# Rescheduling the GpSimd table work and the Vector engine's LightGCN hop loop

A Trainium2 kernel in raw Bass, reviewed for correctness before it was run.

## The reference

~~~python
import numpy as np
import jax
import jax.numpy as jnp
def _softmax(x, axis=-1):
    return jax.nn.softmax(x, axis=axis)
def _gelu(x):
    return jax.nn.gelu(x, approximate=True)
def _silu(x):
    return jax.nn.silu(x)
def _sigmoid(x):
    return jax.nn.sigmoid(x)
def _layernorm(x, axis=-1, eps=1e-05):
    m = jnp.mean(x, axis=axis, keepdims=True)
    v = jnp.var(x, axis=axis, keepdims=True)
    return (x - m) / jnp.sqrt(v + eps)
def _scatter_add(tgt, idx, src, axis=0):
    return tgt.at[idx].add(src)
def _segment_sum(src, seg, n):
    return jax.ops.segment_sum(src, seg, n)
kernel_name = 'mk_gnn_resnorm_d4_gnn_r32_1ccc1c'
def setup_inputs(seed: int=0):
    np.random.seed(seed)
    _w = jnp.asarray
    def _rec_inputs():
        import jax
        import jax.numpy as jnp
        _gk = jax.random.key(seed)
        x = -0.0005121 + 1.001 * jax.random.normal(jax.random.fold_in(_gk, 1), (3125, 64), jnp.float32)
        src = jax.random.randint(jax.random.fold_in(_gk, 2), (100000,), 0, 3125, jnp.int32)
        dst = jax.random.randint(jax.random.fold_in(_gk, 3), (100000,), 0, 3125, jnp.int32)
        _o = jnp.argsort(dst, stable=True)
        src = src[_o]
        dst = dst[_o]
        edge_attr_2 = -0.000414295 + 0.999828 * jax.random.normal(jax.random.fold_in(_gk, 12), (100000, 2), jnp.float32)
        edge_attr_64 = -8.16379e-05 + 0.999858 * jax.random.normal(jax.random.fold_in(_gk, 13), (100000, 64), jnp.float32)
        return (x, src, dst, edge_attr_2, edge_attr_64)
    x, src, dst, edge_attr_2, edge_attr_64 = _rec_inputs()
    def _L0_gnn_setup():
        import jax, jax.numpy as jnp
        import numpy as np
        N = 50000
        EG = 50000
        IN = 64
        OUT = 64
        H = 4
        D = OUT // H
        key = jax.random.key(seed)
        ks = jax.random.split(key, 12)
        s = 1.0 / np.sqrt(IN)
        return {'x': jax.random.normal(ks[0], (N, IN), jnp.float32), 'edge_attr': jax.random.normal(ks[1], (EG, IN), jnp.float32), 'edge_index': jax.random.randint(ks[2], (2, EG), 0, N, jnp.int32), 'Wq': jax.random.uniform(ks[3], (OUT, IN), jnp.float32, -s, s), 'bq': jax.random.uniform(ks[4], (OUT,), jnp.float32, -s, s), 'Wk': jax.random.uniform(ks[5], (OUT, IN), jnp.float32, -s, s), 'bk': jax.random.uniform(ks[6], (OUT,), jnp.float32, -s, s), 'We': jax.random.uniform(ks[7], (OUT, IN), jnp.float32, -s, s), 'be': jax.random.uniform(ks[8], (OUT,), jnp.float32, -s, s), 'Wv': jax.random.uniform(ks[9], (OUT, IN), jnp.float32, -s, s), 'bv': jax.random.uniform(ks[10], (OUT,), jnp.float32, -s, s)}
    _L0_gnn_all = _L0_gnn_setup()
    _L0_gnn_in = {k: v for k, v in _L0_gnn_all.items() if k in ('Wq', 'bq', 'Wk', 'bk', 'We', 'be', 'Wv', 'bv')}
    del _L0_gnn_all
    def _L1_gnn_setup():
        import jax, jax.numpy as jnp
        import numpy as np
        NUM_NODES = 3125
        EMBED_DIM = 64
        NUM_LAYERS = 3
        NUM_EDGES = 100000
        def _lightgcn_embedding(emb, edge_index):
            n = emb.shape[0]
            src, dst = (edge_index[0], edge_index[1])
            deg = jax.ops.segment_sum(jnp.ones(src.shape[0], dtype=emb.dtype), dst, num_segments=n)
            deg_inv_sqrt = jnp.where(deg > 0, jax.lax.rsqrt(jnp.maximum(deg, 1.0)), 0.0)
            w = deg_inv_sqrt[src] * deg_inv_sqrt[dst]
            x = emb
            out = emb
            for _ in range(NUM_LAYERS):
                x = jax.ops.segment_sum(w[:, None] * x[src], dst, num_segments=n)
                out = out + x
            return out / (NUM_LAYERS + 1)
        key = jax.random.key(seed)
        k_emb, k_edge = jax.random.split(key)
        emb = jax.random.normal(k_emb, (NUM_NODES, EMBED_DIM), dtype=jnp.float32) * 0.1
        edge_index = jax.random.randint(k_edge, (2, NUM_EDGES), 0, NUM_NODES, dtype=jnp.int64)
        return {'emb': emb, 'edge_index': edge_index}
    _L1_gnn_all = _L1_gnn_setup()
    _L1_gnn_in = {k: v for k, v in _L1_gnn_all.items() if k in ()}
    del _L1_gnn_all
    def _L2_gnn_setup():
        import jax, jax.numpy as jnp
        import numpy as np
        N_NODES = 3125
        N_EDGES = 100000
        DIM = 64
        key = jax.random.key(seed)
        k1, k2, k3, k4 = jax.random.split(key, 4)
        features = jax.random.normal(k1, (N_NODES, DIM), dtype=jnp.float32)
        attn_w = jax.random.normal(k2, (2 * DIM,), dtype=jnp.float32) / np.sqrt(2 * DIM)
        src = jax.random.randint(k3, (N_EDGES,), 0, N_NODES, dtype=jnp.int32)
        dst = jax.random.randint(k4, (N_EDGES,), 0, N_NODES, dtype=jnp.int32)
        return {'features': features, 'attn_w': attn_w, 'src': src, 'dst': dst}
    _L2_gnn_all = _L2_gnn_setup()
    _L2_gnn_in = {k: v for k, v in _L2_gnn_all.items() if k in ('attn_w',)}
    del _L2_gnn_all
    def _L3_gnn_setup():
        import jax, jax.numpy as jnp
        import numpy as np
        K = 3
        SLOPE = 0.01
        N_NODES = 50000
        N_EDGES = 25000
        D_IN = 64
        D_OUT = 64
        E_DIM = 2
        def _moments(z_e, Wm_list):
            moms = [z_e]
            mu = z_e.mean(axis=0, keepdims=True)
            for k in range(2, K + 1):
                mk = jnp.mean((z_e - mu) ** k, axis=0)
                mk = jnp.sign(mk) * jnp.abs(mk) ** (1.0 / k)
                moms.append(mk @ Wm_list[k - 2].T)
            return moms
        key = jax.random.key(seed)
        ks = jax.random.split(key, 10)
        s = 0.1
        return {'h': jax.random.normal(ks[0], (N_NODES, D_IN), dtype=jnp.float32), 'e': jax.random.normal(ks[1], (N_EDGES, E_DIM), dtype=jnp.float32), 'src': jax.random.randint(ks[2], (N_EDGES,), 0, N_NODES), 'dst': jax.random.randint(ks[3], (N_EDGES,), 0, N_NODES), 'W_fc': jax.random.normal(ks[4], (D_OUT, D_IN), dtype=jnp.float32) * s, 'W_attn': jax.random.normal(ks[5], (1, 2 * D_OUT * K + E_DIM), dtype=jnp.float32) * s, 'W_edge': jax.random.normal(ks[6], (E_DIM, E_DIM), dtype=jnp.float32) * s, 'W_e2n': jax.random.normal(ks[7], (D_OUT, E_DIM), dtype=jnp.float32) * s, 'W_m1': jax.random.normal(ks[8], (D_OUT, D_OUT), dtype=jnp.float32) * s, 'W_m2': jax.random.normal(ks[9], (D_OUT, D_OUT), dtype=jnp.float32) * s}
    _L3_gnn_all = _L3_gnn_setup()
    _L3_gnn_in = {k: v for k, v in _L3_gnn_all.items() if k in ('W_fc', 'W_attn', 'W_edge', 'W_e2n', 'W_m1', 'W_m2')}
    del _L3_gnn_all
    return {'x': x, 'src': src, 'dst': dst, 'edge_attr_2': edge_attr_2, 'edge_attr_64': edge_attr_64, 'L0_gnn_Wq': _L0_gnn_in['Wq'], 'L0_gnn_bq': _L0_gnn_in['bq'], 'L0_gnn_Wk': _L0_gnn_in['Wk'], 'L0_gnn_bk': _L0_gnn_in['bk'], 'L0_gnn_We': _L0_gnn_in['We'], 'L0_gnn_be': _L0_gnn_in['be'], 'L0_gnn_Wv': _L0_gnn_in['Wv'], 'L0_gnn_bv': _L0_gnn_in['bv'], 'L2_gnn_attn_w': _L2_gnn_in['attn_w'], 'L3_gnn_W_fc': _L3_gnn_in['W_fc'], 'L3_gnn_W_attn': _L3_gnn_in['W_attn'], 'L3_gnn_W_edge': _L3_gnn_in['W_edge'], 'L3_gnn_W_e2n': _L3_gnn_in['W_e2n'], 'L3_gnn_W_m1': _L3_gnn_in['W_m1'], 'L3_gnn_W_m2': _L3_gnn_in['W_m2']}
def reference(x, src, dst, edge_attr_2, edge_attr_64, L0_gnn_Wq, L0_gnn_bq, L0_gnn_Wk, L0_gnn_bk, L0_gnn_We, L0_gnn_be, L0_gnn_Wv, L0_gnn_bv, L2_gnn_attn_w, L3_gnn_W_fc, L3_gnn_W_attn, L3_gnn_W_edge, L3_gnn_W_e2n, L3_gnn_W_m1, L3_gnn_W_m2):
    import jax
    import jax.numpy as jnp
    def _L0_gnn_ref(x, edge_attr, edge_index, Wq, bq, Wk, bk, We, be, Wv, bv):
        import jax, jax.numpy as jnp
        import numpy as np
        N = 50000
        EG = 50000
        IN = 64
        OUT = 64
        H = 4
        D = OUT // H
        n = x.shape[0]
        Qh = (x @ Wq.T + bq).reshape(n, H, D)
        Kh = (x @ Wk.T + bk).reshape(n, H, D)
        Vh = (x @ Wv.T + bv).reshape(n, H, D)
        Ee = (edge_attr @ We.T + be).reshape(-1, H, D)
        src = edge_index[0]
        dst = edge_index[1]
        score = (Kh[src] * Qh[dst] * (1.0 / np.sqrt(D)) * Ee).sum(-1)
        score = jnp.exp(jnp.clip(score, -5.0, 5.0))
        msg = Vh[src] * score[..., None]
        wV = jax.ops.segment_sum(msg, dst, num_segments=n)
        return wV.reshape(n, H * D)
    def _L1_gnn_ref(emb, edge_index):
        import jax, jax.numpy as jnp
        import numpy as np
        NUM_NODES = 3125
        EMBED_DIM = 64
        NUM_LAYERS = 3
        NUM_EDGES = 100000
        def _lightgcn_embedding(emb, edge_index):
            n = emb.shape[0]
            src, dst = (edge_index[0], edge_index[1])
            deg = jax.ops.segment_sum(jnp.ones(src.shape[0], dtype=emb.dtype), dst, num_segments=n)
            deg_inv_sqrt = jnp.where(deg > 0, jax.lax.rsqrt(jnp.maximum(deg, 1.0)), 0.0)
            w = deg_inv_sqrt[src] * deg_inv_sqrt[dst]
            x = emb
            out = emb
            for _ in range(NUM_LAYERS):
                x = jax.ops.segment_sum(w[:, None] * x[src], dst, num_segments=n)
                out = out + x
            return out / (NUM_LAYERS + 1)
        return _lightgcn_embedding(emb, edge_index)
    def _L2_gnn_ref(features, attn_w, src, dst):
        import jax, jax.numpy as jnp
        import numpy as np
        N_NODES = 3125
        N_EDGES = 100000
        DIM = 64
        n = features.shape[0]
        d = features.shape[1]
        a_src, a_dst = (attn_w[:d], attn_w[d:])
        s_src = features @ a_src
        s_dst = features @ a_dst
        e = jax.nn.leaky_relu(s_src[src] + s_dst[dst], negative_slope=0.01)
        emax = jax.ops.segment_max(e, dst, num_segments=n)
        ee = jnp.exp(e - emax[dst])
        denom = jax.ops.segment_sum(ee, dst, num_segments=n)
        alpha = ee / denom[dst]
        h = jax.ops.segment_sum(alpha[:, None] * features[src], dst, num_segments=n)
        return jax.nn.elu(h)
    def _L3_gnn_ref(h, e, src, dst, W_fc, W_attn, W_edge, W_e2n, W_m1, W_m2):
        import jax, jax.numpy as jnp
        import numpy as np
        K = 3
        SLOPE = 0.01
        N_NODES = 50000
        N_EDGES = 25000
        D_IN = 64
        D_OUT = 64
        E_DIM = 2
        def _moments(z_e, Wm_list):
            moms = [z_e]
            mu = z_e.mean(axis=0, keepdims=True)
            for k in range(2, K + 1):
                mk = jnp.mean((z_e - mu) ** k, axis=0)
                mk = jnp.sign(mk) * jnp.abs(mk) ** (1.0 / k)
                moms.append(mk @ Wm_list[k - 2].T)
            return moms
        N = h.shape[0]
        D = W_fc.shape[0]
        z = h @ W_fc.T
        z_src = z[src]
        z_dst = z[dst]
        ex = e @ W_edge.T
        wm = [W_m1, W_m2]
        src_m = _moments(z_src, wm)
        dst_m = _moments(z_dst, wm)
        wa = W_attn[0]
        blk = [wa[i * D:(i + 1) * D] for i in range(2 * K)]
        w_e = wa[2 * K * D:]
        a = z_src @ blk[0] + z_dst @ blk[K] + ex @ w_e
        for k in range(1, K):
            a = a + src_m[k] @ blk[k] + dst_m[k] @ blk[K + k]
        att = jnp.where(a > 0, a, SLOPE * a)
        m = jax.ops.segment_max(att, dst, num_segments=N)
        expv = jnp.exp(att - m[dst])
        denom = jax.ops.segment_sum(expv, dst, num_segments=N)
        w = expv / denom[dst]
        ez = ex @ W_e2n.T
        msg = w[:, None] * (z_src + ez)
        return jax.ops.segment_sum(msg, dst, num_segments=N)
    edge_index = jnp.stack([src, dst])
    x = _layernorm(x + _L0_gnn_ref(x, edge_attr_64, edge_index, L0_gnn_Wq, L0_gnn_bq, L0_gnn_Wk, L0_gnn_bk, L0_gnn_We, L0_gnn_be, L0_gnn_Wv, L0_gnn_bv), axis=-1)
    x = _layernorm(x + _L1_gnn_ref(x, edge_index), axis=-1)
    x = _layernorm(x + _L2_gnn_ref(x, L2_gnn_attn_w, src, dst), axis=-1)
    x = _layernorm(x + _L3_gnn_ref(x, edge_attr_2, src, dst, L3_gnn_W_fc, L3_gnn_W_attn, L3_gnn_W_edge, L3_gnn_W_e2n, L3_gnn_W_m1, L3_gnn_W_m2), axis=-1)
    return x
_drawn_inputs = setup_inputs
def setup_inputs(seed=0):
    import zlib
    import numpy as np
    out = dict(_drawn_inputs(seed))
    spreads = {}
    factors = {'edge_attr_2': 8.0,
     'L0_gnn_bq': 5.915,
     'L0_gnn_bk': 5.269,
     'L0_gnn_be': 5.094,
     'L3_gnn_W_edge': 8.0,
     'L3_gnn_W_e2n': 8.0,
     'L3_gnn_W_m1': 8.0,
     'L3_gnn_W_m2': 55.533,
     'L3_gnn_W_attn': 5.152}
    for name, (base, spread) in spreads.items():
        noise = np.random.default_rng([zlib.crc32(name.encode()), seed]).standard_normal(out[name].shape)
        drawn = base * np.exp(spread * noise) if base else spread * noise
        out[name] = jnp.asarray(drawn.astype(out[name].dtype))
    for name, factor in factors.items():
        out[name] = (out[name] * factor).astype(out[name].dtype)
    return out
~~~

## The kernel before

This version passed the check below.

Parts that the change does not touch are left out, as marked.

~~~python
import numpy as np
import concourse.bass as bass
from concourse import mybir
from contextlib import ExitStack, nullcontext
fp32, i32, u8 = mybir.dt.float32, mybir.dt.int32, mybir.dt.uint8
i8 = mybir.dt.int8
bf16, fp16, fp8 = mybir.dt.bfloat16, mybir.dt.float16, mybir.dt.float8e4
ALU, ACT, AX = mybir.AluOpType, mybir.ActivationFunctionType, mybir.AxisListType
P = 128
N, D, E = 3125, 64, 100000
H, DH = 4, 16
NT = -(-N // P)
NP = NT * P
NL = N - (NT - 1) * P
C = 8
ST = P * C
G = -(-E // ST)
PL = (E - (G - 1) * ST) // C
W = 64
TB = -(-(G * C) // P)
TE = E // P
GT = 2
GG = C // GT
WC = 14
KC = NT * WC
DIV = -(-(1 << 16) // WC)
RS = 4
NS = 2
IT = G // NS
BF = 3
NONE = 1.0e6
TL = G * C
UT = 16
TW = 6
QT, QW = 4, 20
UW = 88
KH = NT * TW
ND = 24
NU = -(-TL // UT)
LAST = -(-E // P) - (NU - 1) * UT
SLOTS = 7
LOW_RING = 8
PS = 4
MISS = 2 * UT + UT // QT
SPREAD = 60.0
EA_AT = 96
FEW = 1.0e5
EDGE = 2.0
FP8_ONE = EDGE * 2.0 ** -9
HOP_SCALE = 4096.0
U_SPREAD = 20.0
V_DEPTH = 60.0
C_SCALE = 4096.0
FAR = -1.0e30
LOW = -1.0e20
EPS = 1e-5
RT = 7
KW = 5 * P
NK = NP // KW
MT = 4
assert G % NS == 0 and (E - (G - 1) * ST) % C == 0
def build(nc, x, src, dst, edge_attr_2, edge_attr_64, Wq, bq, Wk, bk, We, be, Wv, bv,
          attn_w, W_fc, W_attn, W_edge, W_e2n, W_m1, W_m2, out):
    ctx = ExitStack()
    with ctx:
        def sb(name, shape, dt=fp32):
            return ctx.enter_context(nc.sbuf_tensor(name, shape, dt))
        def sem(name):
            return ctx.enter_context(nc.semaphore(name))
        def dram(name, shape, dt=fp32):
            return nc.dram_tensor(name, shape, dt, kind="Internal").ap()
        def short_sem(name):
            return nc.alloc_semaphore(name=name)
# ... lines 74 to 150 left out
        bank = [ctx.enter_context(nc.psum_tensor(f"bank{i}", [P, 512], fp32)) for i in range(8)]
# ... lines 152 to 155 left out
        def sb(name, shape, dt=fp32):
            return holder[0].enter_context(nc.sbuf_tensor(name, shape, dt))
# ... lines 158 to 210 left out
        with nc.Block() as block:
# ... lines 212 to 251 left out
            def _(act):
# ... lines 253 to 268 left out
                for k, ts in enumerate(MM0):
                    act.wait_ge(s_done, k + 1)
                    ps = bank[5 + k % 2][:, 0:len(ts) * 3 * D].rearrange("p (t n) -> p t n", n=3 * D)
                    nc.scalar.activation(tab[:, ts[0]:ts[-1] + 1, :], ps[:, :, 0:2 * D], ACT.Copy)
                    nc.scalar.activation(qt[:, ts[0]:ts[-1] + 1, :], ps[:, :, 2 * D:3 * D], ACT.Copy).then_inc(s_taken, 1)
                by_tile = "(t p) f -> p t f"
                act.wait_ge(s_taken, len(MM0))
                act.dma_start(q_tab[0:NP, :].rearrange(by_tile, p=P), qt[:, :, :]).then_inc(s_stored, 16)
                act.wait_ge(s_ones, 1)
                act.dma_start(q_tab[NP:NP + W, :], tmp[0:W, 0, :]).then_inc(s_stored, 16)
                nc.scalar.activation(lo_rows.rearrange("p (k e) -> p k e", k=TB), lo_f, ACT.Copy)
                act.drain()
# ... lines 281 to 419 left out
        holder[0] = counting
        def store_table(tag, pairs, way=lambda eng: nullcontext(), beside=None):
            stored = sem(f"{tag}_stored")
            with nc.Block() as block:
# ... lines 424 to 759 left out
        norms = []
        def layernorm(tag, before, after, replicate=None, beside=None):
            norms.append(tag)
            nth = len(norms)
            aux_in, aux_ok = (sem(f"{tag}_aux_in"), sem(f"{tag}_aux")) if replicate is not None else (None, None)
            with nc.Block() as block:
                @block.vector
                def _(dve):
# ... lines 768 to 783 left out
                    dve.drain()
                    nc.vector.tensor_tensor(xrow[:, :, :], tmp[:, :, :], bc(stat[:, 1, :], 2, D), ALU.mult)
                    dve.drain()
                    after(dve)
                @block.scalar
                def _(act):
                    if replicate is not None:
                        replicate[1](act, aux_in, aux_ok)
                    act.wait_ge(var_ok, nth)
                    nc.scalar.activation(stat[:, 0, :], stat[:, 3, :], ACT.Sqrt).then_inc(std_ok, 1)
                    if beside is not None:
                        beside["act"](act)
                @block.tensor
                def _(pe):
                    if replicate is not None:
                        replicate[0](pe, aux_in, aux_ok)
                    if beside is not None:
                        beside["pe"](pe)
                @block.sync
                def _(sp):
                    if beside is not None:
                        beside["sp"](sp)
                @block.gpsimd
                def _(pool):
                    if beside is not None:
                        beside["pool"](pool)
        worst, worst_t = short_sem("worst_ready"), short_sem("worst_turned")
        count8 = count[:, :, :].bitcast(fp8)
        bits = bits_u8[:, :].bitcast(i32)
        def many(eng):
            return eng.value_load(flag_i[0:1, 0:1], min_val=0, max_val=1)
# ... lines 815 to 819 left out
        parts_new = sb("parts_new", [P, NT, 2, D], fp16)
        dis_one = sb("dis_one", [P, NT])
        g_lo, g_hi = sb("g_lo", [P, G, C]), sb("g_hi", [P, G, C])
        g_lo_hot, g_hi_hot = sb("g_lo_hot", [P, C, P], fp16), sb("g_hi_hot", [P, C, NT], fp16)
        e_ea, e_c, e_low = sb("e_ea", [P, TL, 2]), sb("e_c", [P, TL]), sb("e_low", [P, TL])
        e_rows = sb("e_rows", [P, TB, P])
        first_i = sb("first_i", [NU, UT], i32)
        offsets_i = sb("offsets_i", [NU, MISS + 1], i32)
        marks = sb("marks", [NU, 8, UT])
        held_ok = sb("held_ok", [NU, MISS])
        passed_hots = sb("passed_hots", [NU, UT, NT - 1])
        start_col, high_col, high_hot = sb("start_col", [P, TB]), sb("high_col", [P, TB]), sb("high_hot", [P, TB, NT])
        w_e_rep, wedge_rep, e2nT = sb("w_e_rep", [2, P]), sb("wedge_rep", [2, 2, P]), sb("e2nT", [2, D])
        e_lo, e_hi = (t[:, :, :].rearrange("p g c -> p (g c)") for t in (g_lo, g_hi))
        e_dst = dst_rel[:, :, :].rearrange("p g c -> p (g c)")
        e_start = edge_scratch[:, :, :].rearrange("p g c -> p (g c)")
        e_rel, e_src = (g_edge[:, 2 * i:2 * i + 2, :, :].rearrange("p a c f -> p (a c f)")[:, 0:TL] for i in range(2))
        e_key = hot[:, :, :].rearrange("p c n -> p (c n)")[:, 0:ND * UT]
        late = acc[:, NP // 4:NP + W]
        ea_rows = late[:, 0:TB * 2 * P].rearrange("p (k e c) -> p k e c", k=TB, c=2)
        e_dh = late[:, 0:TL * TW // 2].bitcast(bf16).rearrange("p (t w) -> p t w", w=TW)
        rows_i = e_rows[:, :, :].bitcast(i32)
        read_back(D + 1)
        def l0_before(dve, aux_in, aux_ok):
            nc.vector.tensor_tensor(xrow[:, :, :], xrow[:, :, :], rows[:, :, 0:D], ALU.add)
            nc.vector.tensor_copy(in_deg[:, :], rows[:, :, D])
            dve.drain()
            nc.vector.tensor_scalar(dis[:, :], in_deg[:, :], 1.0, None, ALU.max)
            dve.drain().then_inc(aux_in, 1)
            dve.wait_ge(aux_ok, 1)
            nc.vector.reciprocal(dis[:, :], small[:, 0:NT])
            nc.vector.tensor_scalar(stat[:, 0, :], in_deg[:, :], 1.0, None, ALU.min)
            dve.drain()
            nc.vector.tensor_tensor(dis[:, :], dis[:, :], stat[:, 0, :], ALU.mult)
        def l0_after(dve):
            nc.vector.tensor_scalar(stat[:, 0, :], dis[:, :], HOP_SCALE, None, ALU.mult)
            dve.drain()
            nc.vector.tensor_tensor(qt[:, :, :], xrow[:, :, :], bc(stat[:, 0, :], 2, D), ALU.mult)
            split(dve, parts, qt[:, :, :], tmp[:, :, :])
            nc.vector.tensor_copy(total[:, :, :], xrow[:, :, :])
        def root_degree(act, aux_in, aux_ok):
            act.wait_ge(aux_in, 1)
            nc.scalar.activation(small[:, 0:NT], dis[:, :], ACT.Sqrt).then_inc(aux_ok, 1)
        def split(dve, into, of, rest):
            dve.drain()
# ... lines 865 to 870 left out
        twins = wcat[0:D, 0:2 * D].rearrange("d (k f) -> d k f", k=2)
        t_ready, t_in, t_edges, t_rows, t_ea, t_marks = (short_sem(f"t_{n}") for n in ("ready", "first", "edges", "rows", "ea", "marks"))
        f_in, f_out, f_rep, f_e2n, ea_up, ea_down = (short_sem(f"t_{n}") for n in ("fold_in", "folded", "fold_reps", "fold_e2n", "ea_turned", "ea_copied"))
        ea_groups = [(c, ks) for c in range(2) for ks in (range(0, 4), range(4, TB))]
        def fold_sp(sp):
            head = (TB - 1) * P
            full = TE - head
# ... lines 878 to 883 left out
            sp.dma_start(ea_rows[full:full + 1, TB - 1, 0:E - TE * P, :], edge_attr_2[TE * P:E, :].rearrange("(a e) c -> a e c", a=1)).then_inc(t_ea, 16)
            sp.dma_start(e_dst, edge_tab[2]).then_inc(t_edges, 16)
            sp.dma_start(e_hi, edge_tab[1]).then_inc(t_edges, 16)
            sp.dma_start(e_lo, edge_tab[0]).then_inc(t_edges, 16)
            sp.dma_start(rows_i[:, 0:TB - 1, :], dst[0:head * P].rearrange("(k r e) -> r k e", r=P, e=P)).then_inc(t_rows, 16)
            sp.dma_start(rows_i[0:full, TB - 1, :], dst[head * P:TE * P].rearrange("(r e) -> r e", e=P)).then_inc(t_rows, 16)
            sp.dma_start(rows_i[full:full + 1, TB - 1, 0:E - TE * P], dst[TE * P:E].rearrange("(a e) -> a e", a=1)).then_inc(t_rows, 16)
        def fold_pe(pe):
            twice = wrow[:, 3:5, :].rearrange("d a f -> d (a f)")
            pe.wait_ge(f_in, 1)
# ... lines 894 to 908 left out
        def fold_early(act, aux_in, aux_ok):
# ... lines 910 to 912 left out
            nc.scalar.activation(wedge_rep[:, 1, :], wedge[:, 1:2].to_broadcast([2, P]), ACT.Copy).then_inc(f_in, 1)
            act.wait_ge(f_out, 1)
            nc.scalar.activation(e2nT[:, :], bank[5][0:2, 0:D], ACT.Copy).then_inc(f_rep, 1)
            nc.scalar.activation(edge_w[:, :], bank[5][:, D:D + 2], ACT.Copy)
            nc.scalar.activation(wfcT[:, 0:D], bank[4][:, 0:D], ACT.Copy)
            nc.scalar.activation(wfcT[:, D:D + 2], bank[4][:, D:D + 6].rearrange("p (a b) -> p a b", b=3)[:, :, 0], ACT.Copy)
            for k in range(2):
                nc.scalar.activation(twins[:, k, :], ident[0:D, 0:D], ACT.Copy)
                half = slice(k * D, (k + 1) * D)
                nc.scalar.activation(wmv[half, :], bank[4][half, D + 6:D + 12].rearrange("p (a b) -> p a b", b=3)[:, :, 1 + k], ACT.Copy)
        def fold_act(act):
            act.wait_ge(f_e2n, 1)
            nc.scalar.activation(e2n_rep[:, :, :], bank[3][:, 0:2 * D].rearrange("p (k f) -> p k f", k=2), ACT.Copy)
            for n, (c, ks) in enumerate(ea_groups):
                act.wait_ge(ea_up, n + 1)
                into = e_ea[:, ks[0] * P:min((ks[-1] + 1) * P, TL), c]
                nc.scalar.activation(into, bank[6 + n % 2][:, 0:into.shape[1]], ACT.Copy).then_inc(ea_down, 1)
        first, start_t, high_s, low_s, in_quad, in_unit, held = (marks[:, i, :] for i in range(7))
        quad_first, quad_last, quad_in_unit = (marks[:, 7, 4 * i:4 * i + UT // QT] for i in range(3))
        def by_quad(ap):
            return ap.rearrange("u (q t) -> u q t", t=QT)
        def marks_pool(pool):
            nc.gpsimd.memset(first_i[:, :], N - 1)
            nc.gpsimd.memset(rows_i[:, TB - 1, :], int(NONE))
            nc.gpsimd.memset(ea_rows[:, TB - 1, :, :], 0.0)
            nc.gpsimd.memset(high_hot[:, TB - 1, :], 0.0)
            pool.drain().then_inc(t_ready, 1)
            pool.wait_ge(t_in, 32)
            nc.gpsimd.tensor_copy(first, first_i[:, :])
            pool.drain()
            nc.gpsimd.tensor_copy(quad_first, by_quad(first)[:, :, 0])
            pool.drain()
            nc.gpsimd.tensor_scalar(quad_last, quad_first, float(QW - TW), None, ALU.add)
            nc.gpsimd.tensor_tensor(quad_in_unit, quad_first, first[:, 0:1].to_broadcast([NU, UT // QT]), ALU.subtract)
            pool.drain()
            nc.gpsimd.tensor_tensor(by_quad(held), by_quad(first), bc(quad_last, 2, QT), ALU.subtract)
            pool.drain()
            nc.gpsimd.tensor_scalar(held, held, 0.0, None, ALU.min)
            pool.drain()
            nc.gpsimd.tensor_tensor(by_quad(start_t), by_quad(held), bc(quad_last, 2, QT), ALU.add)
            pool.drain()
            nc.gpsimd.tensor_scalar(low_s, start_t, 1.0 / P, None, ALU.mult)
            nc.gpsimd.tensor_tensor(by_quad(in_quad), by_quad(start_t), bc(quad_first, 2, QT), ALU.subtract)
            nc.gpsimd.tensor_tensor(in_unit, start_t, first[:, 0:1].to_broadcast([NU, UT]), ALU.subtract)
            pool.drain()
            nc.gpsimd.tensor_tensor(passed_hots[:, :, :], bc(low_s, 2, NT - 1), bc(iota[0:NU, 1:NT], 1, UT), ALU.subtract)
            pool.drain()
            nc.gpsimd.tensor_scalar(passed_hots[:, :, :], passed_hots[:, :, :], 0.0, None, ALU.is_ge)
            pool.drain()
            nc.gpsimd.tensor_copy(high_s, passed_hots[:, :, 0])
            for h in range(1, NT - 1):
                pool.drain()
                nc.gpsimd.tensor_tensor(high_s, high_s, passed_hots[:, :, h], ALU.add)
            pool.drain()
            nc.gpsimd.tensor_tensor(low_s, low_s, high_s, ALU.subtract)
            pool.drain()
            nc.gpsimd.tensor_scalar(low_s, low_s, float(P), None, ALU.mult)
            at = 0
            for of, most in ((in_quad, QW - TW), (in_unit, UW - TW), (quad_in_unit, UW - QW)):
                n = of.shape[1]
                nc.gpsimd.tensor_scalar(held[:, 0:n], of, float(most), 0.0, ALU.min, ALU.max)
                pool.drain()
                nc.gpsimd.tensor_copy(offsets_i[:, at:at + n], held[:, 0:n])
                nc.gpsimd.tensor_tensor(held_ok[:, at:at + n], of, held[:, 0:n], ALU.subtract)
                pool.drain()
                at += n
            nc.gpsimd.tensor_scalar(held_ok[:, :], held_ok[:, :], 0.0, None, ALU.is_equal)
            nc.gpsimd.tensor_copy(offsets_i[:, at:at + 1], first[:, 0:1])
            pool.drain().then_inc(t_marks, 1)
        layernorm("l0", l0_before, l0_after, (lambda pe, a, b: None, fold_early),
                  beside=dict(pe=fold_pe, act=fold_act, sp=fold_sp, pool=marks_pool))
        t_stored, t_start, t_made, t_kept = (short_sem(f"t_{n}") for n in ("marks_stored", "starts", "made", "tables_kept"))
        HG = [range(t, min(t + 2, NT)) for t in range(0, NT, 2)]
        both = (parts, parts_new)
        x_ok, agg_ok, agg_used = short_sem("hop_rows"), short_sem("hop_sum"), short_sem("hop_sum_used")
        nc.clear_and_free_semaphores(loop_sems)
        with nc.Block() as block:
            @block.sync
            def _(sp):
                head = (TB - 1) * P
                sp.wait_ge(t_marks, 1)
                for i, t in enumerate((start_t, low_s, high_s)):
                    sp.dma_start(start_tab[i].rearrange("(u t) -> u t", t=UT), t).then_inc(t_stored, 16)
                sp.wait_ge(t_stored, 48)
                sp.dma_start(e_start, start_tab[0].rearrange("(a t) -> a t", a=1).to_broadcast([P, TL])).then_inc(t_start, 16)
                sp.dma_start(e_low[:, :], start_tab[1].rearrange("(a t) -> a t", a=1).to_broadcast([P, TL])).then_inc(t_start, 16)
                for into, i in ((start_col, 0), (high_col, 2)):
                    sp.dma_start(into[:, 0:TB - 1], start_tab[i, 0:head].rearrange("(k r) -> r k", r=P), allow_slow_non_contiguous=True).then_inc(t_start, 16)
                    sp.dma_start(into[0:TL - head, TB - 1:TB], start_tab[i, head:TL].rearrange("(r a) -> r a", a=1), allow_slow_non_contiguous=True).then_inc(t_start, 16)
                at = 0
                for size, n in ((TL, UT), (TL, UT), (TL // QT, UT // QT), (NU, 1)):
                    col = at // TL * UT if at < 2 * TL else 2 * UT if n > 1 else MISS
                    sp.dma_start(offset_tab[at:at + size].rearrange("(u t) -> u t", t=n), offsets_i[:, col:col + n]).then_inc(t_kept, 16)
                    at += size
                sp.dma_start(held_tab, held_ok[:, :]).then_inc(t_kept, 16)
                sp.dma_start(ea_tab, e_ea[:, :, :].rearrange("p t c -> p (t c)")).then_inc(t_kept, 16)
                for n, (table, of) in enumerate(((l3_tab[0], e_rel), (rows_tab, e_rows[:, :, :].rearrange("p k e -> p (k e)")), (l3_tab[3], e_low[:, :]),
                                                 (high_tab, high_hot[:, :, :].rearrange("p k h -> p (k h)")), (l3_tab[1], e_src), (l3_tab[2], e_c[:, :]),
                                                 (key_tab, e_key), (dh_tab, e_dh.rearrange("p t w -> p (t w)")))):
                    sp.wait_ge(t_made, n + 1)
                    sp.dma_start(table, of).then_inc(t_kept, 16)
                sp.wait_ge(t_kept, 16 * 14)
            @block.gpsimd
            def _(pool):
                pool.wait_ge(t_start, 16 * 6)
                pool.wait_ge(t_edges, 48)
                pool.wait_ge(t_rows, 48)
                nc.gpsimd.tensor_tensor(e_rel, e_dst, e_start, ALU.subtract).then_inc(t_made, 1)
                for k in range(TB):
                    of = slice(0, min(P, TL - k * P))
                    last = nc.gpsimd.tensor_scalar(e_rows[of, k, :], rows_i[of, k, :], start_col[of, k:k + 1], None, ALU.subtract)
                last.then_inc(t_made, 1)
                nc.gpsimd.tensor_scalar(e_low[:, :], e_low[:, :], iota_col[:, :], None, ALU.is_equal).then_inc(t_made, 1)
                for k in range(TB):
                    of = slice(0, min(P, TL - k * P))
                    last = nc.gpsimd.tensor_scalar(high_hot[of, k, :], iota[of, 0:NT], high_col[of, k:k + 1], None, ALU.is_equal)
                last.then_inc(t_made, 1)
                pool.drain()
                nc.gpsimd.tensor_scalar(e_src, e_hi, float(P), None, ALU.mult)
                nc.gpsimd.tensor_scalar(e_c[:, :], e_ea[:, :, 0], edge_w[:, 0:1], None, ALU.mult)
                nc.gpsimd.tensor_scalar(e_start, e_ea[:, :, 1], edge_w[:, 1:2], None, ALU.mult)
                nc.gpsimd.tensor_scalar(e_key, e_hi[:, 0:ND * UT], float(TW), None, ALU.mult)
                pool.drain()
                nc.gpsimd.tensor_tensor(e_src, e_src, e_lo, ALU.add)
                nc.gpsimd.tensor_tensor(e_c[:, :], e_c[:, :], e_start, ALU.add)
                nc.gpsimd.tensor_tensor(e_key, e_key, e_rel[:, 0:ND * UT], ALU.add)
                pool.drain()
                nc.gpsimd.tensor_scalar(e_start, e_src, float(N - 1), None, ALU.min)
                pool.drain()
                nc.gpsimd.tensor_copy(e_src.bitcast(i32), e_start)
                pool.drain().then_inc(t_made, 3)
                for w in range(TW):
                    last = nc.gpsimd.tensor_scalar(e_dh[:, :, w], e_rel, float(w), None, ALU.is_equal)
                last.then_inc(t_made, 1)
            @block.scalar
            def _(act):
                spilt = acc[:, 0:NP // 4].bitcast(u8)
                for h in range(NT):
                    act.drain()
                    nc.scalar.activation(spilt, count[:, h, 0:NP], ACT.Copy, scale=1.0 / EDGE, accum_out=out_deg[:, h:h + 1])
            @block.tensor
            def _(pe):
                pe.wait_ge(x_ok, 1)
                for k in range(3):
                    for q, ts in enumerate(HG):
                        m = k * len(HG) + q
                        if m >= 4:
                            pe.wait_ge(agg_used, m - 3)
                        for i, t in enumerate(ts):
                            for h in range(NT):
                                if k > 0 and m % len(HG) == 0 and i == 0 and h % 2 == 0:
                                    pe.wait_ge(x_ok, 1 + (k - 1) * len(HG) + h // 2 + 1)
                                last = nc.tensor.matmul(bank[m % 4][:, i * 2 * D:(i + 1) * 2 * D], count8[:, h, t * P:(t + 1) * P],
                                                        both[k % 2][:, h, :, :].rearrange("p k f -> p (k f)"), start=h == 0, stop=h == NT - 1)
                        last.then_inc(agg_ok, 1)
                        if k == 2 and q == 1:
                            pe.wait_ge(worst, 1)
                            nc.tensor.transpose(bank[7][0:1, 0:P], small[:, 0:1], ident[:, :]).then_inc(worst_t, 1)
            @block.vector
            def _(dve):
                def join(h):
                    if h == 1:
                        nc.vector.tensor_tensor(bits, count[:, 0, 0:NP].bitcast(i32), count[:, 1, 0:NP].bitcast(i32), ALU.bitwise_or)
                    else:
                        nc.vector.tensor_tensor(bits, bits, count[:, h, 0:NP].bitcast(i32), ALU.bitwise_or)
                    if h == NT - 1:
                        dve.drain()
                        nc.vector.tensor_reduce(small[:, 0:1], bits_u8[:, :], AX.X, ALU.max)
                        dve.drain().then_inc(worst, 1)
                nc.vector.tensor_scalar(dis_one[:, :], dis[:, :], 1.0 / FP8_ONE, None, ALU.mult)
                dve.drain().then_inc(x_ok, 1)
                joined = 0
                for k in range(3):
                    for q, ts in enumerate(HG):
                        m = k * len(HG) + q
                        w = slice(ts[0], ts[-1] + 1)
                        dve.wait_ge(agg_ok, m + 1)
                        nc.vector.tensor_reduce(tmp[:, w, :], bank[m % 4][:, 0:len(ts) * 2 * D].rearrange("p (t k f) -> p t f k", k=2, f=D),
                                                AX.X, ALU.add).then_inc(agg_used, 1)
                        dve.drain()
                        nc.vector.tensor_tensor(rows[:, w, 0:D], tmp[:, w, :], bc(dis_one[:, w], 2, D), ALU.mult)
                        dve.drain()
                        if k < 2:
                            into = both[(k + 1) % 2][:, w, :, :]
                            nc.vector.tensor_tensor(qt[:, w, :], rows[:, w, 0:D], bc(dis[:, w], 2, D), ALU.mult)
                            dve.drain()
                            nc.vector.tensor_copy(into[:, :, 0, :], qt[:, w, :])
                            dve.drain()
                            nc.vector.tensor_tensor(into[:, :, 1, :], qt[:, w, :], into[:, :, 0, :], ALU.subtract).then_inc(x_ok, 1)
                        nc.vector.scalar_tensor_tensor(total[:, w, :], rows[:, w, 0:D], 1.0 / HOP_SCALE, total[:, w, :], ALU.mult, ALU.add)
                        if k < 2 and q < len(HG) - 1:
                            joined += 1
                            join(joined)
                assert joined == NT - 1
                dve.wait_ge(worst_t, 1)
                nc.vector.tensor_reduce(sweeps_f[:, 0:1], bank[7][0:1, 0:P], AX.X, ALU.max)
                dve.drain()
                nc.vector.tensor_scalar(flag_i[:, 0:1], sweeps_f[:, 0:1], 16.0, None, ALU.is_ge)
        def sweep_pool(pool, table, width, into, idx_in, rows_in, slot_free, cleared, k=0):
            nj = sweeps(pool)
            with pool.Fori(k * nj, (k + 1) * nj) as j:
                with pool.Fori(0, IT) as it:
                    for s in range(NS):
                        pool.wait_ge(idx_in[s], (j * IT + it + 1) * 16)
                        pass_on(pool)
                        for c in range(C):
                            nc.gpsimd.indirect_dma_start(
                                into[:, s, c, 0:width], None, table, bass.IndirectOffsetOnAxis(ap=idx[:, s, c:c + 1], axis=0)
                            ).then_inc(rows_in[s], 16)
                forget_rows(pool, rows_in, slot_free, cleared, (j + 1) * G + NS)
        def sweep_loads(sp, begun, slot_free, idx_in, k=0):
            nj = sweeps(sp)
# ... lines 1125 to 1140 left out
        with nc.Block() as block:
            @block.sync
            def _(sp):
                with sp.If(many(sp) > 0):
                    sp.dma_start(g_lo[:, :, :].rearrange("p g c -> p (g c)"), edge_tab[0]).then_inc(gl_in, 16)
                    sp.dma_start(g_hi[:, :, :].rearrange("p g c -> p (g c)"), edge_tab[1]).then_inc(gl_in, 16)
                    for k in range(3):
                        sp.wait_ge(scaled, k + 1)
                        sp.dma_start(hop_tab[k].rearrange(by_tile, p=P), qt[:, :, :]).then_inc(stored, 16)
                        sp.wait_ge(stored, 16 * (k + 1))
                        sweep_loads(sp, begun, slot_free, idx_in, k)
# ... lines 1152 to 1158 left out
            def _(dve):
                with dve.If(many(dve) > 0):
                    nc.vector.tensor_scalar(stat[:, 0, :], dis[:, :], HOP_SCALE, None, ALU.mult)
                    dve.drain()
                    nc.vector.tensor_tensor(qt[:, :, :], xrow[:, :, :], bc(stat[:, 0, :], 2, D), ALU.mult)
                    nc.vector.tensor_copy(total[:, :, :], xrow[:, :, :])
                    dve.drain().then_inc(scaled, 1)
                    dve.wait_ge(gl_in, 32)
# ... lines 1167 to 1176 left out
                    nj = sweeps(dve)
                    dve.sem_inc(slot_free, NS)
                    dve.sem_inc(cleared, 1)
                    for k in range(3):
                        reset_windows(dve)
# ... lines 1182 to 1195 left out
                        for q in range(-(-NT // RT)):
                            ts = range(q * RT, min((q + 1) * RT, NT))
                            dve.wait_ge(turned, k * 4 + q + 1)
                            nc.vector.tensor_tensor(tmp[:, ts[0]:ts[-1] + 1, :], bank[q][:, 0:len(ts) * D].rearrange("p (t m) -> p t m", m=D),
                                                    bc(dis[:, ts[0]:ts[-1] + 1], 2, D), ALU.mult)
                        dve.drain()
                        nc.vector.scalar_tensor_tensor(total[:, :, :], tmp[:, :, :], 1.0 / HOP_SCALE, total[:, :, :], ALU.mult, ALU.add)
                        nc.vector.tensor_tensor(qt[:, :, :], tmp[:, :, :], bc(dis[:, :], 2, D), ALU.mult)
                        dve.drain().then_inc(scaled, 1)
            @block.tensor
# ... lines 1206 to 1231 left out
        def l1_before(dve, aux_in, aux_ok):
            nc.vector.tensor_scalar(total[:, :, :], total[:, :, :], 0.25, None, ALU.mult)
            dve.drain()
            nc.vector.tensor_tensor(xrow[:, :, :], xrow[:, :, :], total[:, :, :], ALU.add)
        hopping.close()
        early.close()
# ... lines 1238 to 1257 left out
        layernorm("l1", l1_before, lambda dve: None)
        def attention(tag, table, M, edge_features, way=lambda eng: nullcontext(), prepare=(lambda eng: None,) * 3):
            begun, slot_free, cleared = sem(f"{tag}_begun"), sem(f"{tag}_free"), sem(f"{tag}_cleared")
            idx_in, rows_in = [sem(f"{tag}_idx{s}") for s in range(RS)], [sem(f"{tag}_rows{s}") for s in range(RS)]
# ... lines 1262 to 1421 left out
        EV = 8
# ... lines 1423 to 1425 left out
        SPANS = [range(0, 7), range(7, 13), range(13, 19), range(19, NT)]
        MS = max(len(ts) for ts in SPANS) * P
        MR = 7
# ... lines 1429 to 1431 left out
        diag = work_diag = ctx.enter_context(nc.sbuf_tensor("diag", [P, 2, MT, P], fp32))
# ... lines 1433 to 1507 left out
        SR = 4
# ... lines 1509 to 1512 left out
        with nc.Block() as block:
# ... lines 1514 to 1546 left out
            def _(pool):
                with pool.If(apart(pool) < 1):
# ... lines 1549 to 1560 left out
                    for t in range(NT):
# ... lines 1562 to 1568 left out
                        pool.drain()
                        nc.gpsimd.tensor_tensor(rows[:, t, 0:W1], raw[:, s, 0, :], raw[:, s, 3, :], ALU.add).then_inc(raw_used, 1)
                    pool.drain()
                    nc.gpsimd.tensor_copy(rows[:, :, D + 1], rows[:, :, D])
# ... lines 1573 to 1599 left out
        general = lambda eng: eng.If(apart(eng) > 0)
        nc.clear_and_free_semaphores([t_ready, t_in, t_edges, t_rows, t_ea, t_marks, f_in, f_out, f_rep, f_e2n, ea_up, ea_down, t_stored, t_start, t_made, t_kept,
                                      x_ok, agg_ok, agg_used, worst, worst_t, gl_in, gl_ok, gl_used, gl_done, scaled])
        with nc.Block() as block:
# ... lines 1604 to 1629 left out
        def l2_exp(act, aux_in, aux_ok):
            act.wait_ge(aux_in, 1)
            nc.scalar.activation(total[:, :, :], total[:, :, :], ACT.Exp).then_inc(aux_ok, 1)
        def l2_after(dve):
            nc.vector.memset(root_of[0:D, :], 1.0 / 2.0)
# ... lines 1635 to 1645 left out
        TD = ND * UT
# ... lines 1647 to 1665 left out
        PR = 14
# ... lines 1667 to 1702 left out
        offsets = ctx.enter_context(nc.sbuf_tensor("offsets", [1, 2 * TL + TL // QT + NU], i32))
# ... lines 1704 to 1712 left out
        def tables_sp(sp):
            sp.dma_start(src_i[:, TD:TL], l3_tab[1][:, TD:TL].bitcast(i32)).then_inc(src_in, 16)
            sp.dma_start(low_hot, l3_tab[3]).then_inc(v_in, 16)
            sp.dma_start(high_hots.rearrange("p k h -> p (k h)"), high_tab).then_inc(v_in, 16)
            sp.dma_start(rel_r.rearrange("p k e -> p (k e)"), rows_tab).then_inc(v_in, 16)
            sp.dma_start(c_t, l3_tab[2]).then_inc(terms_in, 16)
            sp.dma_start(offsets[:, :], offset_tab.rearrange("(a n) -> a n", a=1)).then_inc(loop_in, 16)
            sp.dma_start(hi_t, edge_tab[1][:, 0:TD]).then_inc(loop_in, 16)
# ... lines 1721 to 1723 left out
            sp.dma_start(ea_t.rearrange("p t c -> p (t c)"), ea_tab).then_inc(loop_in, 16)
            sp.dma_start(rel_t, l3_tab[0]).then_inc(loop_in, 16)
            sp.dma_start(held_row, held_tab).then_inc(loop_in, 16)
        def shifts_pool(pool):
# ... lines 1728 to 1734 left out
        NPU = NU - ND
# ... lines 1736 to 1750 left out
        CHECK_AT = 3
# ... lines 1752 to 1760 left out
        XP = [range(j, min(j + 4, -(-NT // 2))) for j in range(0, -(-NT // 2), 4)]
        ZG = [range(0, 14, 2), range(1, 14, 2), range(15, NT, 2), range(14, NT, 2)]
        z_bank = (4, 6, 7, 5)
        WG = [range(k, min(k + 3, TB)) for k in range(0, TB, 3)]
        HALF = [slice(0, 13), slice(13, NT)]
# ... lines 1766 to 1785 left out
        with nc.Block() as block:
# ... lines 1787 to 1811 left out
            def _(dve):
# ... lines 1813 to 1860 left out
                def share(k, w):
                    n = k * TW + w
                    of = slice(0, min(P, TL - k * P))
                    if n >= PR:
                        dve.wait_ge(share_used, n - PR + 1)
                    nc.vector.tensor_scalar(shares[of, n % PR, :], rel_r[of, k, :], float(w), windows[of, k, w:w + 1], ALU.is_equal, ALU.mult).then_inc(share_ok, 1)
                for k in range(3):
                    for w in range(TW):
# ... lines 1869 to 2326 left out
        ME = EA_AT + 2
# ... lines 2328 to 2333 left out
        with nc.Block() as block:
# ... lines 2335 to 2342 left out
            def _(dve):
# ... lines 2344 to 2366 left out
                for w in halves:
                    nc.vector.tensor_tensor(tmp[:, w, :], xrow[:, w, :], bc(stat[:, 1, w], 2, D), ALU.subtract).then_inc(shift_ok, 1)
                for k, w in enumerate(halves):
                    dve.wait_ge(square_ok, k + 1)
# ... lines 2371 to 2377 left out
                for w in halves:
                    nc.vector.tensor_tensor(xrow[:, w, :], tmp[:, w, :], bc(stat[:, 1, w], 2, D), ALU.mult).then_inc(out_ok, 1)
            @block.scalar
            def _(act):
                for k, w in enumerate(halves):
                    act.wait_ge(shift_ok, k + 1)
                    nc.scalar.activation(xrow[:, w, :], tmp[:, w, :], ACT.Square).then_inc(square_ok, 1)
                act.wait_ge(var3, 1)
                nc.scalar.activation(stat[:, 0, :], stat[:, 3, :], ACT.Sqrt).then_inc(std3, 1)
                act.wait_ge(out_ok, 1)
                act.dma_start(out[0:2 * RT * P, :].rearrange(by_tile, p=P), xrow[:, 0:2 * RT, :]).then_inc(stored, 16)
# ... lines 2389 to 2395 left out
_INS = ["x", "src", "dst", "edge_attr_2", "edge_attr_64", "L0_gnn_Wq", "L0_gnn_bq", "L0_gnn_Wk", "L0_gnn_bk",
        "L0_gnn_We", "L0_gnn_be", "L0_gnn_Wv", "L0_gnn_bv", "L2_gnn_attn_w", "L3_gnn_W_fc", "L3_gnn_W_attn",
        "L3_gnn_W_edge", "L3_gnn_W_e2n", "L3_gnn_W_m1", "L3_gnn_W_m2"]
def kernel(**inputs):
# ... lines 2400 to 2403 left out
    for name in _INS:
        a = np.ascontiguousarray(inputs[name])
        arrays[f"in_{name}"] = a
        args.append(nc.dram_tensor(f"in_{name}", a.shape, mybir.dt.from_np(a.dtype), kind="ExternalInput").ap())
    out = nc.dram_tensor("out_0", (N, D), fp32, kind="ExternalOutput").ap()
# ... lines 2409 to 2411 left out
~~~

## The change

The change takes the chain that computes window marks out of the first layernorm's block and runs it on GpSimd at the head of the hop block. The work there that needs no window starts (`e_src`, `e_c`, the product part of `e_key`) is pulled forward, so it overlaps the round trip of the marks through DRAM. On the Vector engine the per-hop scaling uses precomputed factors `dis_two` and `dis_sum`, which removes the `rows` intermediate and one drain per step. The OR over count rows that finds the largest edge count is redistributed: fewer joins in the first two hops, whose results feed PE, and more in the last hop.

~~~diff
--- before.py
+++ after.py
@@ -930,14 +930,15 @@
         first, start_t, high_s, low_s, in_quad, in_unit, held = (marks[:, i, :] for i in range(7))
         quad_first, quad_last, quad_in_unit = (marks[:, 7, 4 * i:4 * i + UT // QT] for i in range(3))
         def by_quad(ap):
             return ap.rearrange("u (q t) -> u q t", t=QT)
-        def marks_pool(pool):
+        def clear_pool(pool):
             nc.gpsimd.memset(first_i[:, :], N - 1)
             nc.gpsimd.memset(rows_i[:, TB - 1, :], int(NONE))
             nc.gpsimd.memset(ea_rows[:, TB - 1, :, :], 0.0)
             nc.gpsimd.memset(high_hot[:, TB - 1, :], 0.0)
             pool.drain().then_inc(t_ready, 1)
+        def marks_pool(pool):
             pool.wait_ge(t_in, 32)
             nc.gpsimd.tensor_copy(first, first_i[:, :])
             pool.drain()
             nc.gpsimd.tensor_copy(quad_first, by_quad(first)[:, :, 0])
@@ -979,12 +980,13 @@
             nc.gpsimd.tensor_scalar(held_ok[:, :], held_ok[:, :], 0.0, None, ALU.is_equal)
             nc.gpsimd.tensor_copy(offsets_i[:, at:at + 1], first[:, 0:1])
             pool.drain().then_inc(t_marks, 1)
         layernorm("l0", l0_before, l0_after, (lambda pe, a, b: None, fold_early),
-                  beside=dict(pe=fold_pe, act=fold_act, sp=fold_sp, pool=marks_pool))
+                  beside=dict(pe=fold_pe, act=fold_act, sp=fold_sp, pool=clear_pool))
         t_stored, t_start, t_made, t_kept = (short_sem(f"t_{n}") for n in ("marks_stored", "starts", "made", "tables_kept"))
         HG = [range(t, min(t + 2, NT)) for t in range(0, NT, 2)]
         both = (parts, parts_new)
+        dis_two, dis_sum = stat[:, 2, :], stat[:, 3, :]
         x_ok, agg_ok, agg_used = short_sem("hop_rows"), short_sem("hop_sum"), short_sem("hop_sum_used")
         nc.clear_and_free_semaphores(loop_sems)
         with nc.Block() as block:
             @block.sync
@@ -1005,18 +1007,32 @@
                     sp.dma_start(offset_tab[at:at + size].rearrange("(u t) -> u t", t=n), offsets_i[:, col:col + n]).then_inc(t_kept, 16)
                     at += size
                 sp.dma_start(held_tab, held_ok[:, :]).then_inc(t_kept, 16)
                 sp.dma_start(ea_tab, e_ea[:, :, :].rearrange("p t c -> p (t c)")).then_inc(t_kept, 16)
-                for n, (table, of) in enumerate(((l3_tab[0], e_rel), (rows_tab, e_rows[:, :, :].rearrange("p k e -> p (k e)")), (l3_tab[3], e_low[:, :]),
-                                                 (high_tab, high_hot[:, :, :].rearrange("p k h -> p (k h)")), (l3_tab[1], e_src), (l3_tab[2], e_c[:, :]),
+                for n, (table, of) in enumerate(((l3_tab[1], e_src), (l3_tab[2], e_c[:, :]),
+                                                 (l3_tab[0], e_rel), (rows_tab, e_rows[:, :, :].rearrange("p k e -> p (k e)")), (l3_tab[3], e_low[:, :]),
+                                                 (high_tab, high_hot[:, :, :].rearrange("p k h -> p (k h)")),
                                                  (key_tab, e_key), (dh_tab, e_dh.rearrange("p t w -> p (t w)")))):
                     sp.wait_ge(t_made, n + 1)
                     sp.dma_start(table, of).then_inc(t_kept, 16)
                 sp.wait_ge(t_kept, 16 * 14)
             @block.gpsimd
             def _(pool):
+                marks_pool(pool)
+                pool.wait_ge(t_edges, 48)
+                nc.gpsimd.tensor_scalar(e_src, e_hi, float(P), None, ALU.mult)
+                nc.gpsimd.tensor_scalar(e_c[:, :], e_ea[:, :, 0], edge_w[:, 0:1], None, ALU.mult)
+                nc.gpsimd.tensor_scalar(e_rel, e_ea[:, :, 1], edge_w[:, 1:2], None, ALU.mult)
+                nc.gpsimd.tensor_scalar(e_key, e_hi[:, 0:ND * UT], float(TW), None, ALU.mult)
+                pool.drain()
+                nc.gpsimd.tensor_tensor(e_src, e_src, e_lo, ALU.add)
+                nc.gpsimd.tensor_tensor(e_c[:, :], e_c[:, :], e_rel, ALU.add)
+                pool.drain()
+                nc.gpsimd.tensor_scalar(e_rel, e_src, float(N - 1), None, ALU.min)
+                pool.drain()
+                nc.gpsimd.tensor_copy(e_src.bitcast(i32), e_rel)
+                pool.drain().then_inc(t_made, 2)
                 pool.wait_ge(t_start, 16 * 6)
-                pool.wait_ge(t_edges, 48)
                 pool.wait_ge(t_rows, 48)
                 nc.gpsimd.tensor_tensor(e_rel, e_dst, e_start, ALU.subtract).then_inc(t_made, 1)
                 for k in range(TB):
                     of = slice(0, min(P, TL - k * P))
@@ -1027,21 +1043,9 @@
                     of = slice(0, min(P, TL - k * P))
                     last = nc.gpsimd.tensor_scalar(high_hot[of, k, :], iota[of, 0:NT], high_col[of, k:k + 1], None, ALU.is_equal)
                 last.then_inc(t_made, 1)
                 pool.drain()
-                nc.gpsimd.tensor_scalar(e_src, e_hi, float(P), None, ALU.mult)
-                nc.gpsimd.tensor_scalar(e_c[:, :], e_ea[:, :, 0], edge_w[:, 0:1], None, ALU.mult)
-                nc.gpsimd.tensor_scalar(e_start, e_ea[:, :, 1], edge_w[:, 1:2], None, ALU.mult)
-                nc.gpsimd.tensor_scalar(e_key, e_hi[:, 0:ND * UT], float(TW), None, ALU.mult)
-                pool.drain()
-                nc.gpsimd.tensor_tensor(e_src, e_src, e_lo, ALU.add)
-                nc.gpsimd.tensor_tensor(e_c[:, :], e_c[:, :], e_start, ALU.add)
-                nc.gpsimd.tensor_tensor(e_key, e_key, e_rel[:, 0:ND * UT], ALU.add)
-                pool.drain()
-                nc.gpsimd.tensor_scalar(e_start, e_src, float(N - 1), None, ALU.min)
-                pool.drain()
-                nc.gpsimd.tensor_copy(e_src.bitcast(i32), e_start)
-                pool.drain().then_inc(t_made, 3)
+                nc.gpsimd.tensor_tensor(e_key, e_key, e_rel[:, 0:ND * UT], ALU.add).then_inc(t_made, 1)
                 for w in range(TW):
                     last = nc.gpsimd.tensor_scalar(e_dh[:, :, w], e_rel, float(w), None, ALU.is_equal)
                 last.then_inc(t_made, 1)
             @block.scalar
@@ -1064,9 +1068,9 @@
                                     pe.wait_ge(x_ok, 1 + (k - 1) * len(HG) + h // 2 + 1)
                                 last = nc.tensor.matmul(bank[m % 4][:, i * 2 * D:(i + 1) * 2 * D], count8[:, h, t * P:(t + 1) * P],
                                                         both[k % 2][:, h, :, :].rearrange("p k f -> p (k f)"), start=h == 0, stop=h == NT - 1)
                         last.then_inc(agg_ok, 1)
-                        if k == 2 and q == 1:
+                        if k == 2 and q == 9:
                             pe.wait_ge(worst, 1)
                             nc.tensor.transpose(bank[7][0:1, 0:P], small[:, 0:1], ident[:, :]).then_inc(worst_t, 1)
             @block.vector
             def _(dve):
@@ -1078,10 +1082,14 @@
                     if h == NT - 1:
                         dve.drain()
                         nc.vector.tensor_reduce(small[:, 0:1], bits_u8[:, :], AX.X, ALU.max)
                         dve.drain().then_inc(worst, 1)
+                dve.sem_inc(x_ok, 1)
                 nc.vector.tensor_scalar(dis_one[:, :], dis[:, :], 1.0 / FP8_ONE, None, ALU.mult)
-                dve.drain().then_inc(x_ok, 1)
+                dve.drain()
+                nc.vector.tensor_tensor(dis_two, dis_one[:, :], dis[:, :], ALU.mult)
+                nc.vector.tensor_scalar(dis_sum, dis_one[:, :], 1.0 / HOP_SCALE, None, ALU.mult)
+                dve.drain()
                 joined = 0
                 for k in range(3):
                     for q, ts in enumerate(HG):
                         m = k * len(HG) + q
@@ -1089,19 +1097,18 @@
                         dve.wait_ge(agg_ok, m + 1)
                         nc.vector.tensor_reduce(tmp[:, w, :], bank[m % 4][:, 0:len(ts) * 2 * D].rearrange("p (t k f) -> p t f k", k=2, f=D),
                                                 AX.X, ALU.add).then_inc(agg_used, 1)
                         dve.drain()
-                        nc.vector.tensor_tensor(rows[:, w, 0:D], tmp[:, w, :], bc(dis_one[:, w], 2, D), ALU.mult)
-                        dve.drain()
                         if k < 2:
                             into = both[(k + 1) % 2][:, w, :, :]
-                            nc.vector.tensor_tensor(qt[:, w, :], rows[:, w, 0:D], bc(dis[:, w], 2, D), ALU.mult)
+                            nc.vector.tensor_tensor(qt[:, w, :], tmp[:, w, :], bc(dis_two[:, w], 2, D), ALU.mult)
                             dve.drain()
                             nc.vector.tensor_copy(into[:, :, 0, :], qt[:, w, :])
                             dve.drain()
                             nc.vector.tensor_tensor(into[:, :, 1, :], qt[:, w, :], into[:, :, 0, :], ALU.subtract).then_inc(x_ok, 1)
-                        nc.vector.scalar_tensor_tensor(total[:, w, :], rows[:, w, 0:D], 1.0 / HOP_SCALE, total[:, w, :], ALU.mult, ALU.add)
-                        if k < 2 and q < len(HG) - 1:
+                        for t in ts:
+                            nc.vector.scalar_tensor_tensor(total[:, t, :], tmp[:, t, :], dis_sum[:, t:t + 1], total[:, t, :], ALU.mult, ALU.add)
+                        for _ in range(0 if q >= 12 or k < 2 and q % 2 or k == 2 and q >= 6 else 1 if k < 2 else 2):
                             joined += 1
                             join(joined)
                 assert joined == NT - 1
                 dve.wait_ge(worst_t, 1)
~~~

## The check

The check is the build for the chip, then a run in the instruction-level simulator with its race detector on. The run must end, and the outputs must be finite and agree with the reference within bounds. The ways it can end:

A. it passes
B. a data race: two accesses to the same memory (SBUF, PSUM or DRAM) that nothing orders, a PSUM bank conflict among them
C. a semaphore race: a wait that different increments can meet, or an increment or clear that is not ordered with a wait and can change what the wait sees
D. deadlock or hang: instructions wait on each other for ever, whether the build finds the cycle, the simulator stops, or the run times out
E. NaN or inf turns up in an output or on the way
F. wrong values: finite, but they differ from the reference by more than the check allows
G. a read of memory that was never written or still holds another tile's data, or an access out of bounds
H. the build refuses the kernel: no space, an operand or instruction that the hardware rules do not allow, or a check of the builder such as low-precision accumulation
I. the chip stops the program with an error

## The review, before the run

**Table stores, `t_made` and `t_kept`.** The increments are now 2 (the drain after the `e_src` cast), then 1 each for `e_rel`, `e_rows`, `e_low`, `high_hot`, `e_key` and `e_dh`, which makes 8. The reordered SP list waits for 1..8 in exactly that order. `t_kept` is 4+1+1+8 = 14 DMAs, matching `16 * 14`. Safe.

**GpSimd scratch.** `e_rel` replaces `e_start` as scratch, so the SP broadcast into `e_start` can land while Pool works. Each reuse of `e_rel` (product, clamped source, final difference) has a `pool.drain()` before it. SP reads `e_rel` only at `t_made` 3. `e_key` gets its `e_rel` term after a drain. `e_hi` and `e_lo` are read after `pool.wait_ge(t_edges, 48)`, which covers three DMAs. Safe.

**Moved marks.** `clear_pool` still raises `t_ready` in the layernorm block, so the loads are not starved. `marks_pool` waits for `t_in` 32, and SP waits for `t_marks`. Pool reaches its `t_start` wait only after raising `t_marks`, so there is no cycle. `e_ea` and `edge_w` come from ACT in the earlier block, ordered by the block boundary as before.

**`x_ok`.** The opening `dve.sem_inc(x_ok, 1)` publishes `parts`, which the previous block wrote. Thirteen increments per hop follow for k = 0 and 1. PE's highest waits are 14 and 27. Later increments need `agg_ok`, so only the first can meet `x_ok >= 1`. Safe.

**PSUM.** The `agg_ok`/`agg_used` rotation over four banks is unchanged. `bank[7]` is used only by the transpose.

**`worst`.** Joins number 6+6 in the first two hops and 2×6 in the third, 24 in all, so the assert holds. The last falls at k=2, q=5. PE waits at q=9 (m=35), having needed only `agg_used` 32, so DVE can get there. No deadlock.

**Factors and numerics.** `dis_two` and `dis_sum` occupy `stat` rows 2 and 3, which appear idle between layernorms. A drain separates them from `dis_one` and another from their users. The products are algebraically the same as before. The `[P,1]` fp32 scalar `dis_sum[:, t:t+1]` is a legal pointer scalar. `tmp[:, w]` is rewritten only a whole hop later, with many drains between.

**The `bits` accumulator: least trusted.** `join(h)` issues `nc.vector.tensor_tensor(bits, bits, count[:, h, 0:NP].bitcast(i32), ALU.bitwise_or)`, which reads and writes all of `bits`. Previously there was one join per step, and the next step's `dve.drain()` after its `tensor_reduce` separated consecutive joins.

The new loop runs `join(joined)` twice in one step when k == 2 and q < 6. At k=2, q=0 these are joins 13 and 14, issued back to back. No drain or semaphore wait stands between them, and `join` drains only when `h == NT - 1`. Join 14 therefore reads 800 words that join 13 may still be writing, and overwrites them too. The same pair repeats for q = 1..5.

Program order does not close this. The Trainium skill's "VectorE: DVE Perf Modes" page says the pipeline flush between Vector instructions does not make a same-engine read-after-write safe without synchronisation. The kernel follows that rule elsewhere: the `high_s` accumulation drains before every add, and the ACT loop drains even for the discarded `spilt` output. A race detector on same-engine accesses should report `bits`. The values might come out right in a simulator that executes in order, so the report would come before any numerical failure. A `dve.drain()` between the two joins would close it.

A 12%, B 80%, C 2%, D 1%, E 0.5%, F 2%, G 1%, H 1%, I 0.5%.

Forecast: B.

## The result

The version failed with a data race.

~~~text
RaceCondition: Single-core race (core 0)
READ(bits_u8) without proper synchronization with prior op WRITE(bits_u8) which is DVE instruction #2147, but this READ is only synchronized with DVE instructions through #2144.
Prior Instruction I-5055 : DVE TensorTensor out=[dt.int32@bits_u8_set:[[800, 128], [1, 800]]] in=[dt.int32@bits_u8_set:[[800, 128], [1, 800]], dt.int32@count_set+10452:[[20100, 128], [1, 800]]] op=AluOpType.bitwise_or 
Current Instruction I-5056 : DVE TensorTensor out=[dt.int32@bits_u8_set:[[800, 128], [1, 800]]] in=[dt.int32@bits_u8_set:[[800, 128], [1, 800]], dt.int32@count_set+11256:[[20100, 128], [1, 800]]] op=AluOpType.bitwise_or 
~~~

## The repair

A later version passed the same check. Against the failing version:

~~~diff
--- before.py
+++ after.py
@@ -1103,18 +1103,19 @@
                             nc.vector.tensor_tensor(qt[:, w, :], tmp[:, w, :], bc(dis_two[:, w], 2, D), ALU.mult)
                             dve.drain()
                             nc.vector.tensor_copy(into[:, :, 0, :], qt[:, w, :])
                             dve.drain()
                             nc.vector.tensor_tensor(into[:, :, 1, :], qt[:, w, :], into[:, :, 0, :], ALU.subtract).then_inc(x_ok, 1)
                         for t in ts:
                             nc.vector.scalar_tensor_tensor(total[:, t, :], tmp[:, t, :], dis_sum[:, t:t + 1], total[:, t, :], ALU.mult, ALU.add)
                         for _ in range(0 if q >= 12 or k < 2 and q % 2 or k == 2 and q >= 6 else 1 if k < 2 else 2):
                             joined += 1
+                            dve.drain()
                             join(joined)
                 assert joined == NT - 1
                 dve.wait_ge(worst_t, 1)
                 nc.vector.tensor_reduce(sweeps_f[:, 0:1], bank[7][0:1, 0:P], AX.X, ALU.max)
                 dve.drain()
                 nc.vector.tensor_scalar(flag_i[:, 0:1], sweeps_f[:, 0:1], 16.0, None, ALU.is_ge)
         def sweep_pool(pool, table, width, into, idx_in, rows_in, slot_free, cleared, k=0):
             nj = sweeps(pool)
             with pool.Fori(k * nj, (k + 1) * nj) as j:
~~~

## Why

**The fault.** The new loop line is `for _ in range(0 if q >= 12 or k < 2 and q % 2 or k == 2 and q >= 6 else 1 if k < 2 else 2):`. Its body was `joined += 1` and `join(joined)`. For k == 2 and q < 6 it calls `join` twice in one step.

Each call with `h` above 1 issues `nc.vector.tensor_tensor(bits, bits, count[:, h, 0:NP].bitcast(i32), ALU.bitwise_or)`, which reads and writes the whole of `bits`. `join` drains only inside `if h == NT - 1:`, and both drains there come after the OR. So the second call of a pair reads what the first has just written, with no drain or wait between them.

**Counting the joins.** `HG` holds 13 groups. In hops 0 and 1 a join is issued at q = 0, 2, 4, 6, 8, 10, six per hop, twelve in all. At k = 2, q = 0 come joins 13 and 14, back to back.

The message shows the same pair. A partition of `count_set` is 20100 int32 elements, which over NT = 25 rows is 804 per row. The first OR reads at offset 10452 = 13 × 804 and the second at 11256 = 14 × 804. The tensor named on both sides is `bits_u8_set`, 800 int32 elements, which is NP = 3200 bytes.

The tool places the write at DVE #2147 and says the read is synchronized only through #2144. That fits one step at k = 2. The `tensor_reduce`, or the drain after it if drains are numbered, would be #2144, the two `scalar_tensor_tensor` instructions #2145 and #2146, and join 13 #2147. The numbering of drains is not printed, so this mapping is a reading that fits and not a proof.

**Why the earlier version passed.** It issued one join per step, for q < 12 in the first two hops. Between any two joins lay the next step's `tensor_reduce` and the `dve.drain()` after it. The rewritten hop loop keeps that drain. Single joins, and the first join of each pair, were therefore still ordered. Only the second join of each of the six pairs (q = 0 to 5 at k = 2) was exposed, and the detector stopped at the first.

**The repair.** It adds one line, `dve.drain()`, before `join(joined)`. Before the second join of a pair it makes the first OR finish, so the read and the write of `bits` are ordered. This is a real ordering and does not merely silence the checker.

Before the first join of a step the drain is not needed for `bits`, because the drain after that step's `tensor_reduce` already orders it behind earlier joins. A drain only between the two calls should have been enough; not run.

**Unrelated parts of the change.** The move of `marks_pool`, the reordered table stores, the early `dve.sem_inc(x_ok, 1)`, `dis_two` and `dis_sum`, and the move of the PE transpose to `q == 9` all stand unchanged in the version that passed.

**Not settled.** No run shows whether the failing version's values would have been wrong. The message names only the read; whether the overlapping write would also have been reported is not shown.

## On a chip

Possibly, but nothing shown settles it: the Trainium skill's page "VectorE: DVE Perf Modes" says a same-engine read-after-write with no semaphore between is unsafe on trn2, and it measured stale scalar operands and stale tails of a tile. Here the second OR starts at column 0 and reaches the last columns some 800 elements later, so it may read good data; a stale word would drop the bits of the count row that the first OR of the pair added from the maximum that sets `flag_i`.

## The review in hindsight

The review named the cause, the place and the letter. The deciding step was to evaluate the new `range(...)` expression per hop. That gave 6 + 6 joins, then two per step, and so "joins 13 and 14, issued back to back" at k=2, q=0, which the offsets in the message confirm.

It then looked inside `join` for a drain and found drains only under `h == NT - 1`. It also asked what had separated consecutive joins before: the next step's drain after `tensor_reduce`. That explained why the unchanged `join` body had been safe until then.

Its assert count of 24 and its check that the PE wait at `q == 9` comes after the last join at q=5 closed the neighbouring suspicions. The drain between the two joins that it proposed is, at that point, the line the repair adds.

## What to carry to other kernels

When a helper that updates an accumulator in place is called more often per step, find out which instruction separated two calls before and whether it still lies between them. A drain that every step runs before its calls orders calls in different steps, and does nothing for two calls that follow it in the same step. On the Vector engine program order alone does not order a read behind the previous instruction's write, so check that every call has a drain or a wait before its read, for example at the head of the helper or directly before each call.
